# A change to a kernel

A Trainium2 kernel in raw Bass. Each change is traced through the code before it is run; then its result is given, and at the end why.

## The inputs

From the reference program:

~~~python
kernel_name = 'mk_adaln_ffn_d2_seqx_r8_3b3c16'
~~~

The reference program's inputs, by name, type and shape:

~~~text
x: float32 [32, 32, 256]
itok_B_0_7: int32 [32]
L0_cond_weights: float32 [8, 32, 32]
L0_ffn_Wr: float32 [8, 256]
L0_ffn_Wg: float32 [8, 176, 256]
L0_ffn_Wu: float32 [8, 176, 256]
L0_ffn_Wd: float32 [8, 256, 176]
L1_cond_Wg: float32 [256, 1024]
L1_cond_Wu: float32 [256, 1024]
L1_cond_Wd: float32 [1024, 256]
L1_cond_Ag: float32 [8, 256, 16]
L1_cond_Bg: float32 [8, 16, 1024]
L1_cond_Au: float32 [8, 256, 16]
L1_cond_Bu: float32 [8, 16, 1024]
L1_cond_Ad: float32 [8, 1024, 16]
L1_cond_Bd: float32 [8, 16, 256]
L1_ffn_router_w: float32 [16, 256]
L1_ffn_w_gate: float32 [16, 256, 176]
L1_ffn_w_up: float32 [16, 256, 176]
L1_ffn_w_down: float32 [16, 176, 256]
L1_ffn_sh_gate: float32 [256, 704]
L1_ffn_sh_up: float32 [256, 704]
L1_ffn_sh_down: float32 [704, 256]
L1_ffn_sh_gate_w: float32 [256, 1]
~~~

## The kernel

This version passes the check below. Parts that the changes do not touch are left out, as marked.

~~~python
from contextlib import ExitStack
import numpy as np
import concourse.bass as bass
from concourse import mybir
F32 = mybir.dt.float32
F32R = mybir.dt.float32r
BF16 = mybir.dt.bfloat16
I32 = mybir.dt.int32
U32 = mybir.dt.uint32
ALU = mybir.AluOpType
ACT = mybir.ActivationFunctionType
AX_X = mybir.AxisListType.X
P = 128
H = 256
KH = H // P
B, S = 32, 32
N = B * S
NT = N // P
HALF = N // 2
BG = P // S
SUBJ = 8
RANK = 16
I_EXP = 176
E0, K0 = 8, 2
CAP = max(1, int(1.25 * (N * 2 / E0)))
E1, K1 = 16, 4
I_SH = 704
LOGIT1 = E1 + 2
I_COND = 1024
L0, COND, SH = 0, 1, 2
STAGES = (L0, COND, SH)
NC = {L0: E0 * I_EXP // P, COND: I_COND // P, SH: -(-I_SH // P)}
C0 = {st: sum(NC[o] for o in STAGES if o < st) for st in STAGES}
SLOT_TILES = N * K1 // P + E1 - 1
RING = 4
AHEAD = RING + 2
HALF_I = I_EXP // 2
GU_N = 2 * I_EXP
SLOT_COLS = SLOT_TILES + SLOT_TILES % 2
VALUES = 3
ROUTE_N = VALUES * SLOT_COLS
KIN = {st: KH + (st == COND) for st in STAGES}
MOUT = {st: KH + (st == COND) for st in STAGES}
WIDTH = {st: (2 * KIN[st] + MOUT[st]) * P for st in STAGES}
WMAX = max(WIDTH.values())
SH_TAIL = I_SH - (NC[SH] - 1) * P
assert 2 * SH_TAIL == P
SM_A = 0
SM_BD = SM_A + KH * 2 * P
SM_SPLIT = SM_BD + H
SM_R0 = 0
SM_R1 = SM_R0 + KH * E0
R_N = SM_R1 + KH * LOGIT1
WD_CUTS = (0, NT * ROUTE_N // (2 * H), -(-NT * (2 * ROUTE_N + SLOT_COLS) // (2 * H)), E1)
WD_EXPERTS = ((WD_CUTS[2], WD_CUTS[3]), (WD_CUTS[0], WD_CUTS[1]), (WD_CUTS[1], WD_CUTS[2]))
CS_ID, CS_TRI, CS_N = 0, P, 2 * P
CB_F, CB_HI, CB_LO, CB_N = 0, E0, 2 * E0, 3 * E0
SPREAD = 2
CI_IOTA, CI_BLK, CI_AD = 0, E1, E1 + BG
CI_N = CI_AD + 4
CT_LT, CT_THR = 0, E1 * E1
CT_ROW = CT_THR + NT
CT_TILE = CT_ROW + P
CT_TOK = CT_TILE + SLOT_COLS
CT_N = CT_TOK + NT
W1_PIECES = NC[COND]
W1_EXP = E1 // W1_PIECES
SPLIT_EXP = 2
W1_SPLITS = E1 // SPLIT_EXP
def build(nc, d):
    with ExitStack() as ctx:
        def sb(name, shape, dt=F32):
            return ctx.enter_context(nc.sbuf_tensor(name, shape, dt))
        def sem(name):
            return ctx.enter_context(nc.semaphore(name))
# ... lines 76 to 82 left out
        def sb_under(name, shape, dt):
            with nc.sbuf_tensor(name, shape, dt) as store:
                return store
# ... lines 86 to 89 left out
        w1_dn = sb("w1_dn", [P, E1 * 2 * H])
        def carve(store, sizes):
            at, parts_of = 0, []
            for n in sizes:
                parts_of.append(store[:, at:at + n])
                at += n
            return parts_of
# ... lines 97 to 112 left out
        xT = sb("xT", [P, KH, N])
        oh_row_store = sb_under("oh_row_store", [P, 2 * NT * P], F32R)
        act_f = sb("act_f", [P, KH, N])
        act_hi = sb("act_hi", [P, KH, N], F32R)
# ... lines 117 to 129 left out
        r_top = sb("r_top", [P, NT, 8])
        r_idx = sb("r_idx", [P, NT, 8], U32)
        r_idf = sb("r_idf", [P, NT, 8])
        r_oh = sb("r_oh", [P, K1, NT, E1])
# ... lines 134 to 145 left out
        first = sb("first", [P, E1])
        slot = sb("slot", [P, NT, E1])
        slot_k = sb("slot_k", [P, K1, NT])
        slot_i = sb("slot_i", [P, K1, NT], I32)
        tile_i = sb("tile_i", [P, K1, NT], I32)
        row_i = sb("row_i", [P, K1, NT], I32)
        tile_k = sb("tile_k", [P, K1, NT])
        row_k = sb("row_k", [P, K1, NT])
        own_cmp = sb("own_cmp", [1, SLOT_TILES, E1])
        own_f = sb("own_f", [1, SLOT_TILES])
        own = sb("own", [1, SLOT_TILES], I32)
        empty = sb("empty", [P, SLOT_TILES])
        get_f = sb("get_f", [P, SLOT_TILES])
        put_f = sb("put_f", [P, SLOT_TILES])
        slot_w = sb("slot_w", [P, SLOT_TILES])
        weight_hi = sb("weight_hi", [P, NT, K1], F32R)
        values = sb("values", [P, NT, K1, VALUES])
        get = [sb(f"get{i}", [P, 1], U32) for i in range(RING)]
        put = [sb(f"put{i}", [P, 1], U32) for i in range(RING)]
        w_raw = [sb(f"w_raw{i}", [P, WMAX]) for i in range(2)]
        w_hi = [sb(f"w_hi{i}", [P, WMAX], F32R) for i in range(2)]
        w_lo = [sb(f"w_lo{i}", [P, WMAX], F32R) for i in range(2)]
        silu = [sb(f"silu{i}", [P, HALF]) for i in range(2)]
        hid = [sb(f"hid{i}", [P, HALF]) for i in range(2)]
        hid_hi = [sb(f"hid_hi{i}", [P, HALF], F32R) for i in range(2)]
        hid_lo = [sb(f"hid_lo{i}", [P, HALF], F32R) for i in range(2)]
        oh_row = [v.rearrange("p (t r) -> p t r", t=NT) for v in carve(oh_row_store, [NT * P] * 2)]
        oh_val = [v.rearrange("p (t c) -> p t c", t=NT) for v in carve(oh_val_store, [NT * ROUTE_N] * 2)]
        oh_tile = oh_tile.rearrange("p (t c) -> p t c", t=NT)
        wide = slice(WIDTH[SH], WIDTH[SH] + H)
        xg = [w_raw[0][:, wide], w_raw[1][:, wide]] + carve(sb("xg", [P, 2 * H]), [H] * 2)
        xgT_hi = [sb(f"xgT_hi{i}", [P, P], F32R) for i in range(2)]
        xgT_lo = [sb(f"xgT_lo{i}", [P, P], F32R) for i in range(2)]
        xgT_1 = [sb(f"xgT_1{i}", [P, P]) for i in range(2)]
        t_silu = [silu[i][:, 0:I_EXP] for i in range(2)]
        t_hid = [hid[i][:, 0:I_EXP] for i in range(2)]
        t_hidT = [sb(f"t_hidT{i}", [HALF_I, 2, P]) for i in range(2)]
        t_out = [w_raw[i // 2][:, (i % 2) * H:(i % 2 + 1) * H] for i in range(RING)]
        base = act_f[:].rearrange("p k n -> p (k n)").rearrange("p (t h) -> p t h", t=NT)
        def bank(name):
            return ctx.enter_context(nc.psum_tensor(name, [P, 512], F32))
        Y = [[bank(f"y{m}{s}") for s in range(2)] for m in range(KH)]
        GU = [[bank(f"gu{s}{j}") for j in range(2)] for s in range(2)]
        HA = GU[1]
# ... lines 190 to 198 left out
        s_raw = [sem(f"raw_landed{i}") for i in range(2)]
        s_comb = [sem(f"comb_landed{i}") for i in range(2)]
        s_scr = sem("scratch_written")
        s_zero, s_yb = sem("zeros_ready"), sem("y_b_zeroed")
        s_w1, s_w1d = sem("w1_gate_up_landed"), sem("w1_down_landed")
        s_w1h, s_w1l = sem("w1_hi_ready"), sem("w1_lo_ready")
        s_x2t, s_x2c, s_x2 = sem("x2_turned"), sem("x2_in_sbuf"), sem("x2_in_dram")
        s_ohs, s_slot, s_ids = sem("slot_onehots"), sem("slots_done"), sem("ids_ready")
        s_sgp, s_sgt = sem("sg_turned"), sem("sg_turned_sbuf")
        s_sg, s_sgb = sem("sg_in_dram"), sem("sg_spread")
        s_bt, s_bc, s_base = sem("base_turned"), sem("base_in_sbuf"), sem("base_in_out")
        t_get = sem("get_ready")
        t_in = [sem(f"tile_landed{i}") for i in range(RING)]
        t_xT, t_xTs = sem("tile_turned"), sem("tile_turned_sbuf")
        t_xh, t_xl = sem("tile_turned_hi"), sem("tile_turned_lo")
        t_gu, t_act, t_hd = sem("tile_gate_up"), sem("tile_silu"), sem("tile_hid")
        t_hT, t_hTs = sem("tile_hid_turned"), sem("tile_hid_sbuf")
        t_dn, t_put = sem("tile_down"), sem("tile_out_ready")
        s_acc = [sem("y_b_added"), sem("out_added")]
        s_out = sem("out_written")
        s_whi, s_whd = sem("w_hi_ready"), sem("w_hi_down_ready")
        s_wg, s_w = sem("w_gate_up_split"), sem("w_split")
        s_small = sem("small_split")
        s_g, s_u, s_d = sem("gate_done"), sem("up_done"), sem("down_done")
        s_silu, s_prod, s_h = sem("silu_done"), sem("prod_done"), sem("hid_done")
# ... lines 224 to 236 left out
        s_own = sem("experts_compared")
        s_gated, s_res = sem("shared_gated"), sem("residual_out")
        block = ctx.enter_context(nc.Block())
        def half(s):
            return slice(s * HALF, (s + 1) * HALF)
        def comb_rows(c):
            first, last = c * P // I_EXP, ((c + 1) * P - 1) // I_EXP
            cut = P // 2 if first == last else last * I_EXP - c * P
            return ((first, 0, cut), (last, cut, P))
        def pair(st, n, s):
            return GU[s if st == L0 or isinstance(n, int) and n == 2 * C0[COND] + 1 else 0]
        def run_tiles(eng, step):
            body = (SLOT_TILES - RING - AHEAD) // RING
            for i in range(RING):
                step(i, i)
            with eng.Fori(0, body) as r:
                for j in range(RING):
                    step(RING + j + RING * r, j)
            for i in range(RING + RING * body, SLOT_TILES):
                step(i, i % RING)
        def gu_cols(st):
            return slice(0, 2 * KIN[st] * P)
        def split_cols(q):
            return slice(q * SPLIT_EXP * GU_N, (q + 1) * SPLIT_EXP * GU_N)
        def dn_cols(st):
            return slice(2 * KIN[st] * P, WIDTH[st])
        def select_subject(eng, t):
            dim = [P, t.stop - t.start, S, SUBJ]
            return eng.tensor_tensor(wsel8[:, t], wsub[:].rearrange("p s d -> p d s").unsqueeze(1).broadcast_to(dim),
                                     subj_oh[:, t].unsqueeze(2).broadcast_to(dim), ALU.mult)
        def rows(tail):
            return slice(SH_TAIL if tail else 0, P)
        def tile(i):
            return bass.ds(i, 1)
        def isa(i, lo):
            return not isinstance(i, int) or i >= lo
        def below(i, hi):
            return not isinstance(i, int) or i < hi
        def run_chunks(eng, st, first, last, chunk):
            pairs = (last - first) // 2
            if pairs > 1:
                with eng.Fori(0, pairs) as i:
                    for k in range(2):
                        chunk(C0[st] + first + k + 2 * i, (C0[st] + first + k) % 2)
                first += 2 * pairs
            for c in range(first, last):
                chunk(C0[st] + c, (C0[st] + c) % 2)
        def wait_pos(eng, s, v):
            if not isinstance(v, int) or v > 0:
                eng.wait_ge(s, v)
        @block.sync
        def _(sp):
# ... lines 289 to 293 left out
            def raw(st, c, par):
                wait_pos(sp, s_w, c - 1)
                sp.dma_start(w_raw[par][:, 0:WIDTH[st]], d["w"][st][bass.ds(c - C0[st], 1)]
                             .rearrange("a p n -> (a p) n")).then_inc(s_raw[par], 16)
            def raw_first(st):
                for c in range(C0[st], C0[st] + 2):
                    raw(st, c, c % 2)
            def combs(st, c, par):
                wait_pos(sp, s_h, 2 * c - 2)
                for e, a, b in comb_rows(c):
                    sp.dma_start(comb_b[par][a:b], d["scr"][e:e + 1, :].unsqueeze(1).broadcast_to([1, b - a, N])
                                 ).then_inc(s_comb[par], 16)
# ... lines 306 to 317 left out
            def l0_chunk(c, par):
                combs(L0, c, par)
                raw(L0, c + 2, par)
# ... lines 321 to 329 left out
            def w1_piece(k):
                n = W1_EXP * GU_N
                for j, w in enumerate((w1_raw, w1_gu1)):
                    sp.dma_start(w[:, bass.ds(k * n, n)], d["w1_gu"][:, bass.ds(j * E1 * GU_N + k * n, n)]
                                 ).then_inc(s_w1, 16)
            def cond_chunk(c, par):
                raw(COND, c, par)
                w1_piece(c - C0[COND])
# ... lines 338 to 344 left out
            sp.wait_ge(s_x2c, 4)
            sp.dma_start(d["x2"].rearrange("(t p) h -> p t h", p=P), x_tok[:]).then_inc(s_x2, 16)
            sp.wait_ge(s_bd, 2)
            sp.wait_ge(s_x2, 16)
            def w1_dn_piece(k):
                w = slice(*(e * 2 * H for e in WD_EXPERTS[k]))
                sp.dma_start(w1_dn[0:HALF_I, w], d["w1_dn"][:, w]).then_inc(s_w1d, 16)
# ... lines 352 to 361 left out
            for j in range(2):
                sp.wait_ge(t_in[j], 16)
            w1_dn_piece(2)
            out_tok = d["out"].rearrange("(t p) h -> p t h", p=P)
            for s in range(2):
                t = slice(s * NT // 2, (s + 1) * NT // 2)
                sp.wait_ge(s_bc, KH * (s + 1))
                sp.dma_start(out_tok[:, t], base[:, t]).then_inc(s_base, 16)
            sp.wait_ge(s_out, 16)
        @block.gpsimd
        def _(pool):
            nc.gpsimd.memset(zeros, 0.0).then_inc(s_zero, 1)
            pool.wait_ge(s_in["wsub"], 16)
            pool.wait_ge(s_soh, 1)
            select_subject(nc.gpsimd, slice(NT // 2, NT)).then_inc(s_ws8, 1)
            def low(st, c, par):
                for rounded, split, w in ((s_whi, s_wg, gu_cols(st)), (s_whd, s_w, dn_cols(st))):
                    pool.wait_ge(rounded, c + 1)
                    nc.gpsimd.tensor_tensor(w_lo[par][:, w], w_raw[par][:, w], w_hi[par][:, w].bitcast(F32),
                                            ALU.subtract).then_inc(split, 1)
            low(L0, 0, 0)
            low(L0, 1, 1)
            pool.wait_ge(s_in["small"], 16)
            nc.gpsimd.tensor_copy(small_hi[:], small).then_inc(s_small, 1)
            pool.wait_ge(s_small, 1)
            nc.gpsimd.tensor_tensor(small_lo[:], small, small_hi[:].bitcast(F32),
                                    ALU.subtract).then_inc(s_small, 1)
            for st in (L0, COND):
                run_chunks(pool, st, 2 if st == L0 else 0, NC[st], lambda c, par: low(st, c, par))
            def w1_low(q):
                pool.wait_ge(s_w1h, q + 1)
                w = split_cols(q)
                nc.gpsimd.tensor_tensor(w1_lo[:, w], w1_raw[:, w], w1_hi[:, w].bitcast(F32),
                                        ALU.subtract).then_inc(s_w1l, 1)
            for k in range(NC[SH]):
                low(SH, C0[SH] + k, (C0[SH] + k) % 2)
                for q in (2 * k - 3, 2 * k - 2):
                    if 0 <= q < W1_SPLITS:
                        w1_low(q)
            def gather(i, j):
                pool.wait_ge(t_get, i + 1)
                nc.gpsimd.indirect_dma_start(xg[j], None, d["x2"], bass.IndirectOffsetOnAxis(ap=get[j][:], axis=0)
                                             ).then_inc(t_in[j], 16)
            def scatter(i, j):
                par = j % 2
                if i >= 2:
                    pool.wait_ge(s_acc[par], 8 * (i - par))
                elif i == 1:
                    pool.wait_ge(s_base, 32)
                pool.wait_ge(t_put, i + 1)
                nc.gpsimd.indirect_dma_start((d["y_b"], d["out"])[par],
                                             bass.IndirectOffsetOnAxis(ap=put[j][:], axis=0), t_out[j], None,
                                             bounds_check=N - 1, oob_is_err=False, compute_op=ALU.add
                                             ).then_inc(s_acc[par], 16)
            def step(i, j):
                scatter(i, j)
                if i < SLOT_TILES - AHEAD:
                    gather(i + AHEAD, (j + AHEAD) % RING)
            pool.wait_ge(s_yb, 16)
            pool.wait_ge(s_x2, 16)
            for i in range(AHEAD):
                gather(i, i % RING)
            for i in range(SLOT_TILES):
                step(i, i % RING)
            pool.wait_ge(s_acc[0], 16 * ((SLOT_TILES + 1) // 2))
            pool.wait_ge(s_acc[1], 16 * (SLOT_TILES // 2))
            nc.gpsimd.dma_start(d["out"].rearrange("(p t) h -> p (t h)", p=P),
                                d["y_b"].rearrange("(p t) h -> p (t h)", p=P), accum_op=ALU.add, max_dma_last_dim=NT * H * 4
                                ).then_inc(s_out, 16)
        @block.scalar
        def _(act):
            A = nc.scalar
            def round_gate_up(st, c, par):
                act.wait_ge(s_raw[par], 8 * (c - par) + 16)
                wait_pos(act, s_d if st == COND else s_u, 2 * c - 2)
                w = gu_cols(st)
                A.activation(w_hi[par][:, w], w_raw[par][:, w], ACT.Copy).then_inc(s_whi, 1)
            def round_down(st, c, par):
                wait_pos(act, s_d, 2 * c - 2)
                w = dn_cols(st)
                A.activation(w_hi[par][:, w], w_raw[par][:, w], ACT.Copy).then_inc(s_whd, 1)
            def round_weights(st, c, par):
                round_gate_up(st, c, par)
                round_down(st, c, par)
            def silu_of(st, n, s, tail=False):
                act.wait_ge(*((s_u, n + 1) if tail else (s_g, n + 1)))
                wait_pos(act, s_prod, n - 1)
                gate = pair(st, n, s)[s if tail else 0][0:SH_TAIL if tail else P]
                A.activation(silu[s][rows(tail)], gate, ACT.Silu).then_inc(s_silu, 1)
            def hid_high(st, n, s, tail=False):
                if st == L0:
                    act.wait_ge(s_h, n + 1)
                else:
                    act.wait_ge(s_prod, n + 1)
                wait_pos(act, s_d, n - 1)
                A.activation(hid_hi[s][rows(tail)], hid[s][rows(tail)], ACT.Copy).then_inc(s_hh, 1)
            def chunk_of(st, nxt=None):
                def chunk(c, par):
                    for s in range(2):
                        silu_of(st, 2 * c + s, s)
                        hid_high(st, 2 * c + s, s)
                        if s == (nxt == COND):
                            round_weights(st if nxt is None else nxt, c + 1, 1 - par)
                return chunk
            def units(st, first):
                run_chunks(act, st, first, NC[st] - 1, chunk_of(st))
                c = C0[st] + NC[st] - 1
                chunk_of(st, st + 1)(c, c % 2)
# ... lines 470 to 519 left out
            def turned(b):
                act.wait_ge(s_x2t, b + 1)
                A.activation(x_tok[:, 2 * b:2 * b + 2].rearrange("p t h -> p (t h)"), turn_ps[:],
                             ACT.Copy).then_inc(s_x2c, 1)
            def turned_in(i, par):
                act.wait_ge(t_xT, i + 1)
                if isa(i, 2):
                    act.wait_ge(t_gu, i - 1)
                A.activation(xgT_hi[par][:], xgT_ps[par][:, 0:P], ACT.Copy).then_inc(t_xh, 1)
                A.activation(xgT_1[par][:], xgT_ps[par][:, P:2 * P], ACT.Copy).then_inc(t_xTs, 1)
            def w1_high(q):
                if q == 0:
                    act.wait_ge(s_w1, 16 * KH * W1_PIECES)
                w = split_cols(q)
                A.activation(w1_hi[:, w], w1_raw[:, w], ACT.Copy).then_inc(s_w1h, 1)
            for n in range(2 * NC[SH]):
# ... lines 536 to 551 left out
                if 1 <= n <= W1_SPLITS:
                    w1_high(n - 1)
            def step(i, j):
                par = j % 2
                act.wait_ge(t_gu, i + 1)
                if isa(i, 2):
                    act.wait_ge(t_hd, i - 1)
                A.activation(t_silu[par], gu_ps[par][:, 0:I_EXP], ACT.Silu).then_inc(t_act, 1)
                if below(i, SLOT_TILES - 1):
                    turned_in(i + 1, 1 - par)
                if isinstance(i, int) and 1 <= i < 3:
                    act.wait_ge(s_bt, i)
                    for b in range(2):
                        t = (i - 1) * NT // 2 + 2 * b
                        A.activation(base[:, t:t + 2].rearrange("p t h -> p (t h)"), Y[b][i - 1][:],
                                     ACT.Copy).then_inc(s_bc, 1)
            run_tiles(act, step)
        @block.vector
        def _(dve):
            count = [0]
            def chain(ins):
                count[0] += 1
                ins.then_inc(s_chain, 1)
                dve.wait_ge(s_chain, count[0])
            V = nc.vector
# ... lines 577 to 584 left out
            for q in range(4):
# ... lines 586 to 592 left out
                V.tensor_tensor(wblk[:, t], wsel[:, t].unsqueeze(2).broadcast_to(dim),
                                blkm.unsqueeze(1).unsqueeze(3).broadcast_to(dim), ALU.mult).then_inc(s_blk, 1)
            dve.wait_ge(s_in["idx"], 16)
            chain(V.tensor_copy(idx_f[:], idx_i[:]))
            V.tensor_scalar(lmask[:], idx_f[:], cst0[:, CI_AD:CI_AD + 1], None, ALU.is_equal).then_inc(s_cb16, 1)
            dve.wait_ge(s_in["cst"], 16)
            V.tensor_copy(tri[:], cst[:, CS_TRI:CS_TRI + P]).then_inc(s_cb16, 1)
# ... lines 600 to 602 left out
            def act_low(base, src):
                for s in range(2):
                    for m in range(KH):
                        dve.wait_ge(s_acth, base + s * KH + m + 1)
                        V.tensor_tensor(act_lo[:, m, half(s)], src(m, s), act_hi[:, m, half(s)].bitcast(F32),
                                        ALU.subtract).then_inc(s_actl, 1)
            def shift(lg, ne):
                chain(V.reduce_max(r_max[:], lg, axis=AX_X))
                return V.tensor_tensor(r_lg[:, :, 0:ne], lg, r_max[:].unsqueeze(2).broadcast_to([P, NT, ne]),
                                       ALU.subtract)
            def softmax(ne, j):
                dve.wait_ge(s_exp, j)
                chain(V.reduce_sum(r_sum[:], r_ex[:, :, 0:ne], axis=AX_X))
                chain(V.reciprocal(r_rec[:], r_sum[:]))
                chain(V.tensor_tensor(r_gate[:, :, 0:ne], r_ex[:, :, 0:ne],
                                      r_rec[:].unsqueeze(2).broadcast_to([P, NT, ne]), ALU.mult))
            def top(ne, between=None):
                for t in range(NT):
                    ins = V.max(r_top[:, t, :], r_gate[:, t, 0:ne])
                chain(ins)
                if between:
                    between()
                for t in range(NT):
                    ins = V.max_index(r_idx[:, t, :], r_top[:, t, :], r_gate[:, t, 0:ne])
                chain(ins)
                chain(V.tensor_copy(r_idf[:], r_idx[:]))
            def onehot(out, ne, k):
                iota = cst0[:, CI_IOTA:CI_IOTA + ne].unsqueeze(1).broadcast_to([P, NT, ne])
                return V.tensor_tensor(out[:, k, :, 0:ne], iota,
                                       r_idf[:, :, k].unsqueeze(2).broadcast_to([P, NT, ne]), ALU.is_equal)
            def comb_out():
                for s in range(2):
                    dve.wait_ge(s_cmbT, s + 1)
                    V.tensor_copy(combT_r[0:CB_N, half(s)], combT_ps[s][0:CB_N, :]).then_inc(s_cmbS, 1)
            def product(st, n, s, out, tail=False):
                dve.wait_ge(s_u, n + 1)
                dve.wait_ge(s_silu, n + 1)
                up = pair(st, n, s)[s if tail else 1]
                V.tensor_tensor(out[rows(tail)], silu[s][rows(tail)], up[rows(tail)], ALU.mult).then_inc(s_prod, 1)
            def weigh(st, c, par, s, src):
                dve.wait_ge(s_prod, 2 * c + s + 1)
                if isinstance(c, int) and c < SPREAD:
                    dve.wait_ge(s_sprS, 2 * c + s + 1)
                else:
                    dve.wait_ge(s_comb[par], 16 * (c - par))
                V.tensor_tensor(hid[s][:], src[:], comb_b[par][:, half(s)], ALU.mult).then_inc(s_h, 1)
            def hid_low(n, s, tail=False):
                dve.wait_ge(s_hh, n + 1)
                wait_pos(dve, s_d, n - 1)
                V.tensor_tensor(hid_lo[s][rows(tail)], hid[s][rows(tail)], hid_hi[s][rows(tail)].bitcast(F32),
                                ALU.subtract).then_inc(s_hl, 1)
            def unit(st, c, par, s, tail=False):
                n = 2 * c + s
                product(st, n, s, prod[s] if st == L0 else hid[s], tail)
                if st == L0:
                    weigh(st, c, par, s, prod[s])
                hid_low(n, s, tail)
            def units(st, first):
                run_chunks(dve, st, first, NC[st], lambda c, par: [unit(st, c, par, s) for s in range(2)])
# ... lines 662 to 699 left out
            for s in range(2):
                dve.wait_ge(s_d, 2 * C0[COND] - 1 + s)
                for m in range(KH):
                    V.tensor_tensor(xT[:, m, half(s)], xT[:, m, half(s)], Y[m][s][:], ALU.add).then_inc(s_x1, 1)
                for m in range(KH):
                    dve.wait_ge(s_acth, 4 + s * KH + m + 1)
# ... lines 706 to 709 left out
            def keep_adapter(j, s, ps):
                mask = lmask[:, s * B // 2:(s + 1) * B // 2].unsqueeze(2).broadcast_to([P, B // 2, S])
                V.tensor_tensor(la[:, j, half(s)].rearrange("p (b t) -> p b t", t=S),
                                ps[:].rearrange("p (b t) -> p b t", t=S), mask, ALU.mult).then_inc(s_lam, 1)
            def lora_low(j, s, done):
                dve.wait_ge(s_lah, done)
                V.tensor_tensor(la_lo[:, j, half(s)], la[:, j, half(s)], la_hi[:, j, half(s)].bitcast(F32),
                                ALU.subtract).then_inc(s_lal, 1)
# ... lines 718 to 734 left out
            chain(V.tensor_copy(r_logit[:], logit1_ps.rearrange("p (t e) -> p t e", t=NT)))
            V.tensor_scalar(r_lg[:, :, E1], r_logit[:, :, E1], -1.0, None, ALU.mult).then_inc(s_lgc, 1)
            shift(r_logit[:, :, 0:E1], E1).then_inc(s_rlg, 1)
            unit(SH, c, c % 2, 1)
# ... lines 739 to 746 left out
            chain(V.tensor_tensor(r_kept[:, 1], r_oh[:, 2], r_oh[:, 3], ALU.add))
            V.tensor_tensor(multi[:], r_kept[:, 0], r_kept[:, 1], ALU.add).then_inc(s_oh, 1)
            V.tensor_scalar(r_max[:], r_ex[:, :, E1], 1.0, None, ALU.add)
            chain(V.tensor_scalar(r_sum[:], r_sum[:], 1e-9, None, ALU.max))
# ... lines 751 to 766 left out
            chain(V.tensor_tensor(r_cmp[:], tiles[:].unsqueeze(1).broadcast_to([P, E1, E1]),
                                  cst1[:, CT_LT:CT_LT + E1 * E1].rearrange("p (e f) -> p e f", e=E1), ALU.mult))
            chain(V.reduce_sum(ahead[:], r_cmp[:], axis=AX_X))
            V.tensor_tensor(upto[:], ahead[:], tiles[:], ALU.add)
            chain(V.tensor_scalar(first[:], ahead[:], float(P), -1.0, ALU.mult, ALU.add))
            chain(V.tensor_tensor(slot[:], rank1_ps.rearrange("p (t e) -> p t e", t=NT),
                                  first[:].unsqueeze(1).broadcast_to([P, NT, E1]), ALU.add))
            product(SH, 2 * c + 4, 0, hid[0])
            chain(V.tensor_tensor(r_kept[:].rearrange("p k t e -> p k (t e)"), r_oh[:].rearrange("p k t e -> p k (t e)"),
                                  slot[:].rearrange("p t e -> p (t e)").unsqueeze(1).broadcast_to([P, K1, NT * E1]),
                                  ALU.mult))
            hid_low(2 * c + 4, 0)
            chain(V.reduce_sum(slot_k[:], r_kept[:], axis=AX_X))
            chain(V.tensor_copy(slot_i[:], slot_k[:]))
            shift_by = P.bit_length() - 1
            V.tensor_scalar(tile_i[:], slot_i[:], shift_by, None, ALU.arith_shift_right)
            chain(V.tensor_scalar(row_i[:], slot_i[:], P - 1, None, ALU.bitwise_and))
            V.tensor_copy(tile_k[:], tile_i[:])
            chain(V.tensor_copy(row_k[:], row_i[:]))
            dim = [1, SLOT_TILES, E1]
            V.tensor_tensor(own_cmp[:], cst1[0:1, CT_TILE:CT_TILE + SLOT_TILES].unsqueeze(2).broadcast_to(dim),
                            upto[0:1, :].unsqueeze(1).broadcast_to(dim), ALU.is_ge).then_inc(s_own, 1)
            def slot_rows(k):
                if k >= 2:
                    dve.wait_ge(s_slot, k - 1)
                V.tensor_tensor(oh_row[k % 2], cst1[:, CT_ROW:CT_ROW + P].unsqueeze(1).broadcast_to([P, NT, P]),
                                row_k[:, k].unsqueeze(2).broadcast_to([P, NT, P]), ALU.is_equal)
            def slot_values(k):
                dim = [P, NT, SLOT_COLS]
                chain(V.tensor_tensor(oh_tile, cst1[:, CT_TILE:CT_TILE + SLOT_COLS].unsqueeze(1).broadcast_to(dim),
                                      tile_k[:, k].unsqueeze(2).broadcast_to(dim), ALU.is_equal))
                dim = [P, NT, VALUES, SLOT_COLS]
                V.tensor_tensor(oh_val[k % 2].rearrange("p t (v c) -> p t v c", v=VALUES),
                                oh_tile.unsqueeze(2).broadcast_to(dim),
                                values[:, :, k].unsqueeze(3).broadcast_to(dim), ALU.mult).then_inc(s_ohs, 1)
            n = 2 * c + 5
            for k in range(K1):
                product(SH, n + k, (n + k) % 2, hid[(n + k) % 2])
                slot_rows(k)
                hid_low(n + k, (n + k) % 2)
                slot_values(k)
            product(SH, n + K1, 1, hid[1])
            dve.wait_ge(s_own, 1)
            chain(V.reduce_sum(own_f[:], own_cmp[:], axis=AX_X))
            V.tensor_scalar(own[:], own_f[:], float(E1 - 1), None, ALU.min).then_inc(s_ids, 1)
            hid_low(n + K1, 1)
            def tokens(i, j):
                if isa(i, RING):
                    dve.wait_ge(t_xT, i - RING + 1)
                V.tensor_scalar(get[j][:], get_f[:, tile(i)], 1.0, None, ALU.mult).then_inc(t_get, 1)
            dve.wait_ge(s_slot, K1)
            got = slot_ps[:, 0:SLOT_TILES]
            chain(V.tensor_scalar(get_f[:], got, -1.0, 0.0, ALU.add, ALU.max))
            for i in range(RING):
                tokens(i, i)
            V.tensor_copy(slot_w[:], slot_ps[:, SLOT_COLS:SLOT_COLS + SLOT_TILES])
            chain(V.tensor_scalar(empty[:], got, 0.0, float(4 * N), ALU.is_equal, ALU.mult))
            V.tensor_tensor(slot_w[:], slot_w[:], slot_ps[:, 2 * SLOT_COLS:2 * SLOT_COLS + SLOT_TILES], ALU.add)
            chain(V.scalar_tensor_tensor(out=put_f[:], in0=got, scalar=-1.0, in1=empty[:], op0=ALU.add, op1=ALU.add))
            def turned_low(i, par):
                dve.wait_ge(t_xTs, i + 1)
                V.tensor_tensor(xgT_lo[par][:], xgT_ps[par][:, 0:P], xgT_hi[par][:].bitcast(F32),
                                ALU.subtract).then_inc(t_xl, 1)
            c = C0[SH] + NC[SH] - 1
            product(SH, 2 * c, 0, hid[0], tail=True)
            hid_low(2 * c, 0, tail=True)
            product(SH, 2 * c + 1, 1, hid[1], tail=True)
            turned_low(0, 0)
            hid_low(2 * c + 1, 1, tail=True)
            gated = [base[:, s * NT // 2:(s + 1) * NT // 2].rearrange("p t h -> p (t h)")
                     .rearrange("p (m n) -> p m n", m=KH) for s in range(2)]
            def gate_shared(s):
                dve.wait_ge(s_sgb, 16)
                dve.wait_ge(s_d, 2 * (C0[SH] + NC[SH]) - 1 + s)
                for m in range(KH):
                    V.tensor_tensor(gated[s][:, m], Y[m][s][:], sg_b[:, half(s)], ALU.mult).then_inc(s_gated, 1)
            def add_x1(s):
                dve.wait_ge(s_gated, KH * (s + 1))
                for m in range(KH):
                    V.tensor_tensor(xT[:, m, half(s)], xT[:, m, half(s)], gated[s][:, m], ALU.add).then_inc(s_res, 1)
            gate_shared(0)
            def hidden(i, par):
                dve.wait_ge(t_act, i + 1)
                if isa(i, 2):
                    dve.wait_ge(t_hT, i - 1)
                V.tensor_tensor(t_hid[par], t_silu[par], gu_ps[par][:, I_EXP:GU_N], ALU.mult).then_inc(t_hd, 1)
            def output(i, j):
                dve.wait_ge(t_dn, i + 1)
                if isa(i, RING):
                    dve.wait_ge(s_acc[j % 2], 8 * (i - j % 2) - 16)
                V.tensor_scalar(put[j][:], put_f[:, tile(i)], 1.0, None, ALU.mult)
                V.tensor_scalar(t_out[j], out_ps[j % 2], slot_w[:, tile(i)], None, ALU.mult).then_inc(t_put, 1)
            def turned_hidden(i, par):
                dve.wait_ge(t_hT, SLOT_TILES if not below(i, SLOT_TILES - 2) else i + 1)
                if isa(i, 2):
                    dve.wait_ge(t_dn, i - 1)
                V.tensor_copy(t_hidT[par][:].rearrange("p k n -> p (k n)"), hidT_ps[par]).then_inc(t_hTs, 1)
            def step(i, j):
                hidden(i, j % 2)
                if below(i, SLOT_TILES - 1):
                    turned_low(i + 1, 1 - j % 2)
                if isinstance(i, int) and i < 2:
                    add_x1(i)
                    if i == 0:
                        gate_shared(1)
                if isa(i, 1):
                    turned_hidden(i - 1, 1 - j % 2)
                if isa(i, 2):
                    output(i - 2, (j - 2) % RING)
                if below(i, SLOT_TILES - RING):
                    tokens(i + RING, j)
            run_tiles(dve, step)
            last = SLOT_TILES - 1
            turned_hidden(last, last % 2)
            output(last - 1, (last - 1) % RING)
            output(last, last % RING)
        @block.tensor
        def _(pe):
            T = nc.tensor
            def mm3(out, w, x, start, stop):
                T.matmul(out, w[0], x[0], start=start, stop=False)
                T.matmul(out, w[0], x[1], start=False, stop=False)
                return T.matmul(out, w[1], x[0], start=False, stop=stop)
            def parts(t, *ix):
                return tuple(a[ix] for a in t)
            ACTV, SMALL, LA = (act_hi, act_lo), (small_hi, small_lo), (la_hi, la_lo)
            A = slice(None)
# ... lines 894 to 901 left out
            def logits(ps, done, off, ne):
                pe.wait_ge(s_in["routers"], 16)
                for t in range(NT):
                    if t % 4 == 0:
                        pe.wait_ge(s_actf, done + (t // 4 + 1) * KH)
                    for k in range(KH):
                        last = T.matmul(ps[:, t * ne:(t + 1) * ne], act_f[:, k, t * P:(t + 1) * P],
                                        routers[:, off + k * ne:off + (k + 1) * ne], start=k == 0, stop=k == KH - 1)
                last.then_inc(s_logit, 1)
            eye = cst[:, CS_ID:CS_ID + P]
            def comb_transposed():
                pe.wait_ge(s_cmb, 1)
                for t in range(NT):
                    ins = T.transpose(combT_ps[t // 4][0:CB_N, (t % 4) * P:(t % 4 + 1) * P], comb[:, t], eye)
                    if t % 4 == 3:
                        ins.then_inc(s_cmbT, 1)
            def comb_spread():
                pe.wait_ge(s_sel, 1)
                for c in range(SPREAD):
                    for s in range(2):
                        pe.wait_ge(s_cmbS, s + 1)
                        if c == 1:
                            pe.wait_ge(s_cmbF, s + 1)
                        T.matmul(Y[c][s][:], sel[0:CB_N, c * P:(c + 1) * P], combT_r[0:CB_N, half(s)], start=True,
                                 stop=True).then_inc(s_sprd, 1)
            def ranks():
                pe.wait_ge(s_cb16, 3)
                pe.wait_ge(s_oh, 1)
                oh = r_ohb[:].rearrange("p k t e -> p (k t e)")
                total = K0 * NT * E0
                T.matmul(rank_ps[:, 0:total], tri[:], oh, start=True, stop=False)
                for b in range(1, K0 * NT):
                    last = T.matmul(rank_ps[:, b * E0:total], ones[:], oh[:, 0:total - b * E0], start=False,
                                    stop=b == K0 * NT - 1)
                last.then_inc(s_rank, 1)
            def gate_up(st, c, par, s, lora=False, between=None, tail=False):
                n, K = 2 * c + s, KIN[st]
                back = 2 if st == L0 or tail and s == 1 else 1
# ... lines 940 to 978 left out
            def middle(st, c, par, start=False, stop=False):
                gate_up(st, c, par, 0)
                down(st, c - 1, 1 - par, 1, start=start)
                gate_up(st, c, par, 1)
                down(st, c, par, 0, stop=stop)
# ... lines 984 to 1029 left out
            for s in range(2):
                pe.wait_ge(s_lal, 4 + s + 1)
                for m in range(KH):
                    off = SM_BD + m * P
                    last = mm3(Y[m][s][:], parts(SMALL, A, slice(off, off + P)), parts(LA, A, 0, half(s)), False, True)
                last.then_inc(s_bd, 1)
            def ranks1():
# ... lines 1037 to 1046 left out
            def turn_gate():
                pe.wait_ge(s_cmb, 2)
                pe.wait_ge(s_x2c, 4)
                T.transpose(turn_ps[0:NT, 0:P], sg[:], eye).then_inc(s_sgp, 1)
            def slots(k):
                pe.wait_ge(s_ohs, k + 1)
                for t in range(NT):
                    last = T.matmul(slot_ps, oh_row[k % 2][:, t], oh_val[k % 2][:, t], start=k == 0 and t == 0,
                                    stop=k == K1 - 1 and t == NT - 1)
                last.then_inc(s_slot, 1)
            def turn_x2(b):
                if b:
                    pe.wait_ge(s_x2c, b)
                for t in range(2 * b, 2 * b + 2):
                    for m in range(KH):
                        last = T.transpose(turn_ps[:, (t % 2) * H + m * P:(t % 2) * H + (m + 1) * P],
                                           act_f[:, m, t * P:(t + 1) * P], eye)
                last.then_inc(s_x2t, 1)
            def turn_in(i, j):
                par = j % 2
                pe.wait_ge(t_in[j], 4 * (i - j) + 16)
                if isa(i, 2):
                    pe.wait_ge(t_xTs, i - 1)
                    pe.wait_ge(t_xl, i - 1)
                for k in range(KH):
                    last = T.transpose(xgT_ps[par][:, k * P:(k + 1) * P], xg[j][:, k * P:(k + 1) * P], eye)
                last.then_inc(t_xT, 1)
            c = C0[SH]
            pe.wait_ge(s_actl, 5 * KH)
            gate_up(SH, c, c % 2, 0)
            pe.wait_ge(s_actl, 6 * KH)
            logits(logit1_ps, 2 * KH, SM_R1, LOGIT1)
            turn_x2(0)
# ... lines 1080 to 1100 left out
            down(SH, c - 1, (c - 1) % 2, 1)
            turn_in(0, 0)
            down(SH, c, c % 2, 0, stop=True, tail=True)
            def tile_gate_up(i, par, e):
                pe.wait_ge(t_xh, i + 1)
                if isa(i, 2):
                    pe.wait_ge(t_hd, i - 1)
                w_hi, w_lo = (w[:, bass.ds(e * GU_N, GU_N)] for w in (w1_hi, w1_lo))
                T.matmul(gu_ps[par], xgT_hi[par][:], w_hi, start=True, stop=False)
                T.matmul(gu_ps[par], xgT_hi[par][:], w_lo, start=False, stop=False)
                pe.wait_ge(t_xTs, i + 1)
                T.matmul(gu_ps[par], xgT_1[par][:], w1_gu1[:, bass.ds(e * GU_N, GU_N)], start=False, stop=False)
                pe.wait_ge(t_xl, i + 1)
                T.matmul(gu_ps[par], xgT_lo[par][:], w_hi, start=False, stop=True).then_inc(t_gu, 1)
            def turn_hidden(i, par):
                pe.wait_ge(t_hd, i + 1)
                if isa(i, 2):
                    pe.wait_ge(t_hTs, i - 1)
                for k in range(2):
                    last = T.transpose(hidT_ps[par][:, k * P:(k + 1) * P], t_hid[par][:, k * HALF_I:(k + 1) * HALF_I], eye)
                last.then_inc(t_hT, 1)
            def tile_down(i, par, e):
                pe.wait_ge(t_hTs, i + 1)
                if isa(i, 2):
                    pe.wait_ge(t_put, i - 1)
                for k in range(2):
                    last = T.matmul(out_ps[par], t_hidT[par][:, k], w1_dn[0:HALF_I, bass.ds((e * 2 + k) * H, H)],
                                    start=k == 0, stop=k == 1)
                last.then_inc(t_dn, 1)
            def expert(i):
                return pe.value_load(own[0:1, tile(i)], min_val=0, max_val=E1 - 1)
            def turn_base(s):
                pe.wait_ge(s_res, KH * (s + 1))
                for t in range(4):
                    for m in range(KH):
                        last = T.transpose(Y[t // 2][s][:, (t % 2) * H + m * P:(t % 2) * H + (m + 1) * P],
                                           xT[:, m, (4 * s + t) * P:(4 * s + t + 1) * P], eye)
                last.then_inc(s_bt, 1)
            def step(i, j, e, first=False, more=True):
                par = j % 2
                if not first:
                    tile_gate_up(i, par, e[2])
                if more:
                    e = e + [expert(i + 1)]
                if not first and below(i, SLOT_TILES - 1):
                    turn_in(i + 1, (j + 1) % RING)
                if isinstance(i, int) and 1 <= i < 3:
                    turn_base(i - 1)
                if isa(i, 2):
                    if isinstance(i, int) and i == 2:
                        pe.wait_ge(s_w1d, 16 * len(WD_EXPERTS))
                    if isinstance(i, int) and i < 4:
                        pe.wait_ge(s_bc, KH * (i - 1))
                    tile_down(i - 2, par, e[0])
                if isa(i, 1):
                    turn_hidden(i - 1, 1 - par)
                return e[1:]
            pe.wait_ge(s_ids, 1)
            e = [None, None, expert(0)]
            pe.wait_ge(s_w1l, W1_SPLITS)
            pe.wait_ge(s_prod, 2 * (C0[SH] + NC[SH]) - 1)
            tile_gate_up(0, 0, e[2])
            pe.wait_ge(s_prod, 2 * (C0[SH] + NC[SH]))
            turn_in(1, 1)
            down(SH, c, c % 2, 1, stop=True, tail=True)
            body = 2 * RING
            loops = (SLOT_TILES - RING - 1) // body
            end = RING + body * loops
            held = [pe.alloc_register(f"held_expert{k}") for k in range(3)]
            def hold(e):
                for reg, v in zip(held, e):
                    pe.reg_mov(reg, v)
            def take():
                return [pe.snap(reg, min_val=0, max_val=E1 - 1) for reg in held]
            for i in range(RING):
                e = step(i, i, e, first=i == 0)
            hold(e)
            with pe.Fori(0, loops) as r:
                e = take()
                for j in range(body):
                    e = step(RING + j + body * r, j % RING, e)
                hold(e)
            e = take()
            for i in range(end, SLOT_TILES):
                e = step(i, i % RING, e, more=i < SLOT_TILES - 1)
            last = SLOT_TILES - 1
            turn_hidden(last, last % 2)
            tile_down(last - 1, (last - 1) % 2, e[0])
            tile_down(last, last % 2, e[1])
def chunks(gate, up, down):
    k, i = gate.shape
    n = i // P
    def cols(w):
        return w.reshape(k // P, P, n, P).transpose(2, 1, 0, 3).reshape(n, P, k)
    return np.ascontiguousarray(np.concatenate([cols(gate), cols(up), down.reshape(n, P, -1)], axis=2))
def on_partitions(w):
    return w.reshape(KH, P, -1).transpose(1, 0, 2)
def kernel(**inputs):
# ... lines 1199 to 1206 left out
    wc = chunks(np.concatenate([a["L1_cond_Wg"], lo_b(a["L1_cond_Bg"])]),
                np.concatenate([a["L1_cond_Wu"], lo_b(a["L1_cond_Bu"])]),
                np.concatenate([a["L1_cond_Wd"], flat(a["L1_cond_Ad"])], axis=1))
    sh = [a["L1_ffn_sh_" + k] for k in ("gate", "up", "down")]
    full = I_SH - SH_TAIL
    ws = chunks(sh[0][:, 0:full], sh[1][:, 0:full], sh[2][0:full])
    rest = np.zeros((1, P, WIDTH[SH]), np.float32)
    rest[0, :, 0:KH * P] = on_partitions(np.concatenate([sh[0][:, full:], sh[1][:, full:]], axis=1)).reshape(P, -1)
    rest[0, P - SH_TAIL:, 2 * KH * P:] = sh[2][full:]
    ws = np.concatenate([ws, rest])
    w1_gu = np.concatenate([a["L1_ffn_w_gate"], a["L1_ffn_w_up"]], axis=2)
    w1_gu = w1_gu.reshape(E1, KH, P, GU_N).transpose(2, 1, 0, 3).reshape(P, -1)
    w1_dn = a["L1_ffn_w_down"].reshape(E1, 2, HALF_I, H).transpose(2, 0, 1, 3).reshape(HALF_I, -1)
    la = np.stack([on_partitions(flat(a["L1_cond_Ag"])), on_partitions(flat(a["L1_cond_Au"]))], axis=2)
    small = np.concatenate([
        la.reshape(P, -1), lo_b(a["L1_cond_Bd"])], axis=1)
    routers = np.concatenate([
        on_partitions(a["L0_ffn_Wr"].T).reshape(P, -1),
        on_partitions(np.concatenate([a["L1_ffn_router_w"].T, a["L1_ffn_sh_gate_w"], np.zeros((H, 1), np.float32)],
                                     axis=1)).reshape(P, -1)], axis=1)
    cst = np.zeros((P, CS_N), np.float32)
    cst[:, CS_ID:CS_ID + P] = np.eye(P)
# ... lines 1229 to 1242 left out
    arrays = {
        "sel": sel, "cst0": cst0, "cst1": cst1, "w1_gu": w1_gu, "w1_dn": w1_dn, "cst": cst, "idx": a["itok_B_0_7"].reshape(1, B),
        "idx_t": np.repeat(a["itok_B_0_7"].reshape(NT, BG), S, axis=1).T, "small": small, "routers": routers,
        "wsub": np.tile(a["L0_cond_weights"].transpose(1, 0, 2), (BG, 1, 1)),
# ... lines 1247 to 1251 left out
    d = {k: nc.dram_tensor("in_" + k, v.shape, mybir.dt.from_np(v.dtype), kind="ExternalInput").ap()
         for k, v in arrays.items()}
    d["w"] = {L0: d["w0"], COND: d["wc"], SH: d["ws"]}
    d["scr"] = nc.dram_tensor("scr", (E0, N), F32, kind="Internal").ap()
    d["sg"] = nc.dram_tensor("sg_tok", (N,), F32, kind="Internal").ap()
    d["x2"] = nc.dram_tensor("x2", (N, H), F32, kind="Internal").ap()
    d["y_b"] = nc.dram_tensor("y_b", (N, H), F32, kind="Internal").ap()
    d["out"] = nc.dram_tensor("out", (N, H), F32, kind="ExternalOutput").ap()
# ... lines 1260 to 1263 left out
~~~

## The check

Each version is built for the chip and then run in the instruction-level simulator with its race detector on. The run must end, and the outputs must be finite and agree with the reference within bounds. A version can fail by a data race, a semaphore race, a deadlock, NaN or inf, wrong values, a read of memory that it has not written, or a refusal by the build. The simulator fills memory that was never written with NaN and refuses most reads of bytes that still belong to an earlier tile.

## Change 1, to the kernel above

~~~diff
--- before.py
+++ after.py
@@ -33,7 +33,8 @@
 C0 = {st: sum(NC[o] for o in STAGES if o < st) for st in STAGES}
 SLOT_TILES = N * K1 // P + E1 - 1
 RING = 4
-AHEAD = RING + 2
+XG = 8
+AHEAD = XG + 2
 HALF_I = I_EXP // 2
 GU_N = 2 * I_EXP
 SLOT_COLS = SLOT_TILES + SLOT_TILES % 2
@@ -155,13 +156,11 @@
         own_f = sb("own_f", [1, SLOT_TILES])
         own = sb("own", [1, SLOT_TILES], I32)
         empty = sb("empty", [P, SLOT_TILES])
-        get_f = sb("get_f", [P, SLOT_TILES])
-        put_f = sb("put_f", [P, SLOT_TILES])
         slot_w = sb("slot_w", [P, SLOT_TILES])
         weight_hi = sb("weight_hi", [P, NT, K1], F32R)
         values = sb("values", [P, NT, K1, VALUES])
-        get = [sb(f"get{i}", [P, 1], U32) for i in range(RING)]
-        put = [sb(f"put{i}", [P, 1], U32) for i in range(RING)]
+        get = sb("get", [P, SLOT_TILES], U32)
+        put = sb("put", [P, SLOT_TILES], U32)
         w_raw = [sb(f"w_raw{i}", [P, WMAX]) for i in range(2)]
         w_hi = [sb(f"w_hi{i}", [P, WMAX], F32R) for i in range(2)]
         w_lo = [sb(f"w_lo{i}", [P, WMAX], F32R) for i in range(2)]
@@ -173,7 +172,8 @@
         oh_val = [v.rearrange("p (t c) -> p t c", t=NT) for v in carve(oh_val_store, [NT * ROUTE_N] * 2)]
         oh_tile = oh_tile.rearrange("p (t c) -> p t c", t=NT)
         wide = slice(WIDTH[SH], WIDTH[SH] + H)
-        xg = [w_raw[0][:, wide], w_raw[1][:, wide]] + carve(sb("xg", [P, 2 * H]), [H] * 2)
+        xg = carve(sb("xg", [P, 2 * H]), [H] * 2) + [w[i][:, wide] for w in (w_raw, w_hi, w_lo) for i in range(2)]
+        xg = [v.bitcast(F32) for v in xg]
         xgT_hi = [sb(f"xgT_hi{i}", [P, P], F32R) for i in range(2)]
         xgT_lo = [sb(f"xgT_lo{i}", [P, P], F32R) for i in range(2)]
         xgT_1 = [sb(f"xgT_1{i}", [P, P]) for i in range(2)]
@@ -208,7 +208,7 @@
         s_sg, s_sgb = sem("sg_in_dram"), sem("sg_spread")
         s_bt, s_bc, s_base = sem("base_turned"), sem("base_in_sbuf"), sem("base_in_out")
         t_get = sem("get_ready")
-        t_in = [sem(f"tile_landed{i}") for i in range(RING)]
+        t_in = [sem(f"tile_landed{i}") for i in range(XG)]
         t_xT, t_xTs = sem("tile_turned"), sem("tile_turned_sbuf")
         t_xh, t_xl = sem("tile_turned_hi"), sem("tile_turned_lo")
         t_gu, t_act, t_hd = sem("tile_gate_up"), sem("tile_silu"), sem("tile_hid")
@@ -246,7 +246,7 @@
         def pair(st, n, s):
             return GU[s if st == L0 or isinstance(n, int) and n == 2 * C0[COND] + 1 else 0]
         def run_tiles(eng, step):
-            body = (SLOT_TILES - RING - AHEAD) // RING
+            body = (SLOT_TILES - 2 * RING - 2) // RING
             for i in range(RING):
                 step(i, i)
             with eng.Fori(0, body) as r:
@@ -399,8 +399,9 @@
                     if 0 <= q < W1_SPLITS:
                         w1_low(q)
             def gather(i, j):
-                pool.wait_ge(t_get, i + 1)
-                nc.gpsimd.indirect_dma_start(xg[j], None, d["x2"], bass.IndirectOffsetOnAxis(ap=get[j][:], axis=0)
+                if i >= XG:
+                    pool.wait_ge(t_xT, i - XG + 1)
+                nc.gpsimd.indirect_dma_start(xg[j], None, d["x2"], bass.IndirectOffsetOnAxis(ap=get[:, i:i + 1], axis=0)
                                              ).then_inc(t_in[j], 16)
             def scatter(i, j):
                 par = j % 2
@@ -410,17 +411,18 @@
                     pool.wait_ge(s_base, 32)
                 pool.wait_ge(t_put, i + 1)
                 nc.gpsimd.indirect_dma_start((d["y_b"], d["out"])[par],
-                                             bass.IndirectOffsetOnAxis(ap=put[j][:], axis=0), t_out[j], None,
+                                             bass.IndirectOffsetOnAxis(ap=put[:, i:i + 1], axis=0), t_out[j], None,
                                              bounds_check=N - 1, oob_is_err=False, compute_op=ALU.add
                                              ).then_inc(s_acc[par], 16)
             def step(i, j):
                 scatter(i, j)
                 if i < SLOT_TILES - AHEAD:
-                    gather(i + AHEAD, (j + AHEAD) % RING)
+                    gather(i + AHEAD, (i + AHEAD) % XG)
             pool.wait_ge(s_yb, 16)
             pool.wait_ge(s_x2, 16)
+            pool.wait_ge(t_get, 1)
             for i in range(AHEAD):
-                gather(i, i % RING)
+                gather(i, i % XG)
             for i in range(SLOT_TILES):
                 step(i, i % RING)
             pool.wait_ge(s_acc[0], 16 * ((SLOT_TILES + 1) // 2))
@@ -810,19 +812,13 @@
             chain(V.reduce_sum(own_f[:], own_cmp[:], axis=AX_X))
             V.tensor_scalar(own[:], own_f[:], float(E1 - 1), None, ALU.min).then_inc(s_ids, 1)
             hid_low(n + K1, 1)
-            def tokens(i, j):
-                if isa(i, RING):
-                    dve.wait_ge(t_xT, i - RING + 1)
-                V.tensor_scalar(get[j][:], get_f[:, tile(i)], 1.0, None, ALU.mult).then_inc(t_get, 1)
             dve.wait_ge(s_slot, K1)
             got = slot_ps[:, 0:SLOT_TILES]
-            chain(V.tensor_scalar(get_f[:], got, -1.0, 0.0, ALU.add, ALU.max))
-            for i in range(RING):
-                tokens(i, i)
+            V.tensor_scalar(get[:], got, -1.0, 0.0, ALU.add, ALU.max).then_inc(t_get, 1)
             V.tensor_copy(slot_w[:], slot_ps[:, SLOT_COLS:SLOT_COLS + SLOT_TILES])
             chain(V.tensor_scalar(empty[:], got, 0.0, float(4 * N), ALU.is_equal, ALU.mult))
             V.tensor_tensor(slot_w[:], slot_w[:], slot_ps[:, 2 * SLOT_COLS:2 * SLOT_COLS + SLOT_TILES], ALU.add)
-            chain(V.scalar_tensor_tensor(out=put_f[:], in0=got, scalar=-1.0, in1=empty[:], op0=ALU.add, op1=ALU.add))
+            V.scalar_tensor_tensor(out=put[:], in0=got, scalar=-1.0, in1=empty[:], op0=ALU.add, op1=ALU.add)
             def turned_low(i, par):
                 dve.wait_ge(t_xTs, i + 1)
                 V.tensor_tensor(xgT_lo[par][:], xgT_ps[par][:, 0:P], xgT_hi[par][:].bitcast(F32),
@@ -854,7 +850,6 @@
                 dve.wait_ge(t_dn, i + 1)
                 if isa(i, RING):
                     dve.wait_ge(s_acc[j % 2], 8 * (i - j % 2) - 16)
-                V.tensor_scalar(put[j][:], put_f[:, tile(i)], 1.0, None, ALU.mult)
                 V.tensor_scalar(t_out[j], out_ps[j % 2], slot_w[:, tile(i)], None, ALU.mult).then_inc(t_put, 1)
             def turned_hidden(i, par):
                 dve.wait_ge(t_hT, SLOT_TILES if not below(i, SLOT_TILES - 2) else i + 1)
@@ -873,8 +868,6 @@
                     turned_hidden(i - 1, 1 - j % 2)
                 if isa(i, 2):
                     output(i - 2, (j - 2) % RING)
-                if below(i, SLOT_TILES - RING):
-                    tokens(i + RING, j)
             run_tiles(dve, step)
             last = SLOT_TILES - 1
             turned_hidden(last, last % 2)
@@ -1064,7 +1057,7 @@
                 last.then_inc(s_x2t, 1)
             def turn_in(i, j):
                 par = j % 2
-                pe.wait_ge(t_in[j], 4 * (i - j) + 16)
+                pe.wait_ge(t_in[j], 2 * (i - j) + 16)
                 if isa(i, 2):
                     pe.wait_ge(t_xTs, i - 1)
                     pe.wait_ge(t_xl, i - 1)
@@ -1143,7 +1136,7 @@
                 if more:
                     e = e + [expert(i + 1)]
                 if not first and below(i, SLOT_TILES - 1):
-                    turn_in(i + 1, (j + 1) % RING)
+                    turn_in(i + 1, (j + 1) % XG)
                 if isinstance(i, int) and 1 <= i < 3:
                     turn_base(i - 1)
                 if isa(i, 2):
@@ -1178,11 +1171,11 @@
             with pe.Fori(0, loops) as r:
                 e = take()
                 for j in range(body):
-                    e = step(RING + j + body * r, j % RING, e)
+                    e = step(RING + j + body * r, (RING + j) % XG, e)
                 hold(e)
             e = take()
             for i in range(end, SLOT_TILES):
-                e = step(i, i % RING, e, more=i < SLOT_TILES - 1)
+                e = step(i, i % XG, e, more=i < SLOT_TILES - 1)
             last = SLOT_TILES - 1
             turn_hidden(last, last % 2)
             tile_down(last - 1, (last - 1) % 2, e[0])
~~~

### Trace

1. The hunks in order.
   - Constants: `XG = 8`, and `AHEAD` goes from 6 to 10.
   - Buffers: `get_f`, `put_f` and the two rings of `[P, 1]` U32 tiles become single `get` and `put` of `[P, SLOT_TILES]` U32.
   - `xg` grows to 8 buffers: two in its own store, then the `wide` columns of `w_raw`, `w_hi` and `w_lo`, all bitcast to F32.
   - Semaphores: `t_in` grows to 8.
   - `run_tiles`: new formula for `body`.
   - Pool: `gather` waits on `t_xT` instead of `t_get`, with one `t_get` wait up front. Gather and scatter offsets are columns of `get` and `put`.
   - Vector: `tokens` is removed, `get` is written once, the last `chain` becomes a plain write of `put`, and the per-tile `put[j]` write goes.
   - Tensor: `turn_in` waits for `2 * (i - j) + 16`, and `step` receives j modulo 8.

2. Trip counts. `SLOT_TILES` = 1024*4/128 + 15 = 47. The old body was (47-4-6)//4 = 9 and the new one is (47-8-2)//4 = 9. Scalar and vector therefore still run tiles 0..3, 4..39 and 40..46. On the tensor engine, loops = (47-5)//8 = 5 and end = 44.

3. Are the new indices consistent? The Fori passes `RING + j + body * r` with `(RING + j) % XG`.
   - r=0, j=0: i=4, slot 4, and `turn_in(5, 5)`.
   - r=0, j=3: i=7, slot 7, and `turn_in(8, 0)`.
   - r=2, j=5: i=25, slot 1, and `turn_in(26, 2)`.
   - Last i=45: slot 5, and `turn_in(46, 6)`.
   - The gather uses `(i + AHEAD) % XG`, so tile 26 goes to slot 2 and tile 46 to slot 6.

   Parity is j%2 in both forms, so every pair agrees.

4. Does the landed count match the number of gathers on a slot? Tile 8 on slot 0 waits for 2*8+16 = 32, its second gather. Tile 26 on slot 2 waits for 64, its fourth. Tile 46 on slot 6 waits for 96, its sixth. Can two gathers on one semaphore be in flight together? The Trainium skill, DMA page, warns that a shared semaphore can then fill early. Gather 8 waits for `t_xT` >= 1. That comes from `turn_in(0, 0)`, after its own wait for `t_in[0]` >= 16. So the first 16 have all arrived before gather 8 is issued, and the same holds for each later pair. The sync engine's `wait_ge(t_in[j], 16)` for j 0 and 1 is likewise met only by gathers 0 and 1.

5. Reuse of an `xg` buffer. Gather i overwrites what `turn_in(i-8)` reads, and it waits for `t_xT` >= i-7, the increment on the last transpose of that tile. Gather 10 waits for 3 and gather 46 for 39. The write-after-read is closed.

6. Who else owns `wide`? `WIDTH[SH]` = 6*128 = 768 and `WMAX` = `WIDTH[COND]` = 9*128 = 1152, so `wide` = 768:1024.
   - In the SH stage, raw loads write 0:768, and `round_gate_up`, `round_down` and `low` touch 0:512 and 512:768.
   - `t_out` takes w_raw 0:512. None of these overlap `wide`.

   In COND, `dn_cols` is 768:1152 in raw, hi and lo, read last by tensor-engine matmuls and by pool's `low`. Could a gather write `w_hi` or `w_lo` before those reads end? Pool first waits for `t_get` >= 1, which vector signals after `dve.wait_ge(s_slot, K1)`. The fourth `s_slot` comes from SH-stage matmuls that follow the COND matmuls on the tensor queue. The TensorE page of the Trainium skill says matmuls complete in program order. Pool's own subtractions in COND were waited for by the tensor engine through the split semaphores, so they lie in that chain too. Parts of `down` are left out, but the printed chain does not hang on them.

7. Types. `v.bitcast(F32)` on `w_hi[par][:, w]` is the form that the pool subtraction already uses, and 4 bytes stay 4 bytes. The gather writes F32 and the transpose reads F32, and no SH matmul reads columns from 768 up as F32R. COND does read them as F32R, but before these writes.

8. The `get` values. `got` holds token+1, or 0 for an empty row. `tensor_scalar(get, got, -1.0, 0.0, add, max)` gives 0..1023, nonnegative before the U32 store. Input is one PSUM tensor and output is SBUF, which vector may do. For `put`, a filled row gives 0..1023. An empty one gives 0-1+4096 = 4095, above `bounds_check` 1023 and dropped. The second input, `empty`, is in SBUF, so only one tensor comes from PSUM. The numbers match those of the float copies.

9. Are `get` and `put` ready when read? Each `gather` follows `t_get` >= 1, attached to the very instruction that writes all 47 columns. `put` has no increment of its own. Scatter 0 waits for `t_put` >= 1, attached to `output(0)`'s write of `t_out[0]`, much later on the same strict FIFO. Between them `output(0)` waits for `t_dn`, which goes back through `t_hTs` to vector's `turned_hidden(0)`. Every marker follows the `put` write by several vector instructions that signal.

10. The lost `chain` also covered `slot_w`. The skill's VectorE page warns that a same-engine read after write can be stale without a semaphore. The copy into `slot_w` is covered by the chained `empty` before the add reads it, and `empty` by that same chain before `put` reads it. The add's result is next read as a scalar in `output(0)`. Before that, `product` raises `s_prod`, scalar's `hid_high` answers with `s_hh`, and `hid_low` waits for it. The round trip puts the add behind a wait.

11. PSUM: can the tensor engine overwrite `slot_ps` while `put` is being computed? Its bank assignment is left out. `turn_in(0, 0)` is released by gather 0, after a `t_get` that already preceded the `slot_w` reads, so that release point stays in the same place relative to them. `tile_gate_up(0)` waits for `s_prod` from a product placed after the `put` write. No printed wait before a bank reuse was removed.

12. Deadlock? Before any scatter, pool needs gather 8 (`t_xT` 1) and gather 9 (`t_xT` 2). `turn_in(0, 0)` needs only `t_in[0]`. `turn_in(1, 1)` follows `tile_gate_up(0)`, which needs `s_w1l` = 8. Those come from `w1_low`, issued earlier on pool: k=5 gives q=7 and the excluded 8. In steady state, gather i+10 follows scatter i and needs `t_xT` >= i+3, from `turn_in(i+2)` in tensor step i+1. That step precedes `tile_down(i)`, so it cannot depend on scatter i+1. Tile i+10 itself is wanted only at tensor step i+9. Vector loses its `t_xT` waits and gains none. No cycle forms.

13. Space: the two 188-byte U32 arrays replace two 188-byte float arrays and eight small tiles, so there is no growth. Four more semaphores are small against the 256 on the core, of which some are reserved.

14. Forecast: the printed lines leave no open fault. The riskiest new access is the gather into `w_hi` and `w_lo` at 768:1024, closed by `dve.wait_ge(s_slot, K1)` followed by `pool.wait_ge(t_get, 1)`. The unchained `put` is next, closed by `t_put`. What remains is left-out allocation lines and an F32 write into F32R storage. A pass is expected.

Verdict before the run: it passes the check (chance of passing: 85 in 100).

### Result

The version passed the check. It also gave the right result on a Trainium2 chip.

## Why change 1 passed

A near version failed with a data race:

~~~text
RaceCondition: Single-core race (core 0)
WRITE(act_f) without proper synchronization with prior op READ(oh_row_store) which is PE instruction #1210, but this WRITE is only synchronized with PE instructions through #1205.
Prior Instruction I-3330 :  PE Matmult wait:S[tile_landed1]>=16 out=[dt.float32@gu11_set+256:[[512, 128], [1, 128]]] in=[dt.float32@cst_set:[[256, 128], [1, 128]], dt.float32@oh_row_store_set+256:[[2048, 128], [1, 128]]] start_tensor_calc=True stop_tensor_calc=True is_transpose=True tile_size=(128, 128) tile_position=(0, 0) 
[cut]
~~~

From that version to this one:

~~~diff
--- before.py
+++ after.py
@@ -172,5 +172,7 @@
         oh_val = [v.rearrange("p (t c) -> p t c", t=NT) for v in carve(oh_val_store, [NT * ROUTE_N] * 2)]
         oh_tile = oh_tile.rearrange("p (t c) -> p t c", t=NT)
-        xg = [v.bitcast(F32) for v in carve(oh_row_store, [H] * XG)]
+        wide = slice(WIDTH[SH], WIDTH[SH] + H)
+        xg = carve(sb("xg", [P, 2 * H]), [H] * 2) + [w[i][:, wide] for w in (w_raw, w_hi, w_lo) for i in range(2)]
+        xg = [v.bitcast(F32) for v in xg]
         xgT_hi = [sb(f"xgT_hi{i}", [P, P], F32R) for i in range(2)]
         xgT_lo = [sb(f"xgT_lo{i}", [P, P], F32R) for i in range(2)]
~~~

The easiest place to break was the home of the eight gather buffers. `oh_row_store` comes from `sb_under`, which closes its allocation before returning, and `act_f` is allocated next. Both hold 2048 four-byte columns, and the message reports them as overlapping. `base` is a view of `act_f`, and `gate_shared(0)` writes its first 1024 columns.

The near version carved `xg` from `oh_row_store`, so `xg[1]` was columns 256 to 511. The message names the read: the transpose waiting for `tile_landed1`, from `turn_in(1, 1)`, PE #1210. The write is likely the first one in `gate_shared(0)`. Its tensor-side wait, `s_d` at `2 * (C0[SH] + NC[SH]) - 1`, is met by `down(SH, c, c % 2, 0, stop=True, tail=True)`. `tile_gate_up(0, 0, e[2])` follows with four matmuls, then `turn_in(1, 1)`. That fits #1205 against #1210.

Here two buffers have their own store and six use columns 768:1024 of `w_raw`, `w_hi` and `w_lo`. No `base` write touches them. SH weights end at column 768 and `t_out` at 512. The COND use of 768:1152 lies behind `dve.wait_ge(s_slot, K1)` and `pool.wait_ge(t_get, 1)`. The deciding rule, from code and message: a write must wait for another engine's last read of the same bytes, whatever the tensor's name.

The trace in hindsight. The forecast was right. Step 6 decided it: it recomputed `WIDTH[SH]` = 768 and `WIDTH[COND]` = 1152 and put the COND users behind `s_slot` and `t_get`. It never named the `act_f`, `base` and `oh_row_store` overlap where the near version raced; this version has no gather buffer there. Step 11 rested on the left-out bank assignment of `slot_ps`, and step 6 partly on left-out tensor-engine order. The pass settles both for the checker, and the F32 gather into F32R storage that step 14 left open. The separate chip run gave the right result.

To carry over. When gather buffers move into borrowed storage, list every tensor and view on those bytes, including ones allocated over a released store, and check that each later writer waits for the new last reader, not only for the old one.
